# A change to a kernel

A Trainium2 kernel in raw Bass. Each change is traced through the code before it is run; then its result is given, and at the end why.

## The inputs

From the reference program:

~~~python
kernel_name = 'mk_xattn_ffn_d4_seqx_r8_3d54bd'
~~~

The reference program's inputs, by name, type and shape:

~~~text
x: float32 [4, 256, 128]
ctx_1024: float32 [4, 512, 128]
mask_BxS2_bf0: bool [4, 512]
L0_xattn_Wq: float32 [128, 1024]
L0_xattn_bq: float32 [1024]
L0_xattn_Wk: float32 [128, 1024]
L0_xattn_bk: float32 [1024]
L0_xattn_Wv: float32 [128, 1024]
L0_xattn_bv: float32 [1024]
L0_xattn_Wo: float32 [1024, 128]
L0_xattn_bo: float32 [128]
L0_ffn_W_r: float32 [128, 128]
L0_ffn_W_k: float32 [128, 128]
L0_ffn_W_v: float32 [128, 128]
L0_ffn_mu_r: float32 [128]
L0_ffn_mu_k: float32 [128]
L1_xattn_w_query: float32 [128, 16, 64]
L1_xattn_b_query: float32 [16, 1, 64]
L1_xattn_w_value: float32 [128, 16, 64]
L1_xattn_b_value: float32 [16, 1, 64]
L1_xattn_w_key: float32 [128, 16, 64]
L1_xattn_b_key: float32 [16, 1, 64]
L1_xattn_w_projection: float32 [16, 128, 64]
L1_xattn_b_projection: float32 [1, 128]
L1_ffn_g_info: float32 [12, 2, 128]
L1_ffn_W_qkv: float32 [128, 384]
L1_ffn_W_proj: float32 [128, 128]
L1_ffn_b_proj: float32 [128]
L2_ffn_enc_W: float32 [128, 256]
L2_ffn_enc_b: float32 [256]
L2_ffn_s2c_W: float32 [256, 64]
L2_ffn_s2c_b: float32 [64]
L2_ffn_rW1: float32 [64, 64]
L2_ffn_rb1: float32 [64]
L2_ffn_rW2: float32 [64, 8]
L2_ffn_rb2: float32 [8]
L2_ffn_We1: float32 [8, 64, 128]
L2_ffn_be1: float32 [8, 128]
L2_ffn_We2: float32 [8, 128, 64]
L2_ffn_be2: float32 [8, 64]
L2_ffn_c2s_W: float32 [64, 256]
L2_ffn_c2s_b: float32 [256]
L2_ffn_dec_W: float32 [256, 128]
L2_ffn_dec_b: float32 [128]
L2_ffn_ln_g: float32 [128]
L2_ffn_ln_b: float32 [128]
L3_xattn_Wq: float32 [128, 128]
L3_xattn_bq: float32 [128]
L3_xattn_Wk: float32 [128, 128]
L3_xattn_bk: float32 [128]
L3_xattn_Wv: float32 [128, 128]
L3_xattn_bv: float32 [128]
L3_xattn_Wo: float32 [128, 128]
L3_xattn_bo: float32 [128]
L3_ffn_Wg: float32 [128, 8]
L3_ffn_bg: float32 [8]
L3_ffn_W1: float32 [8, 128, 128]
L3_ffn_b1: float32 [8, 128]
L3_ffn_W2: float32 [8, 128, 128]
L3_ffn_b2: float32 [8, 128]
~~~

## The kernel

This version passes the check below. Parts that the changes do not touch are left out, as marked.

~~~python
from contextlib import ExitStack
import concourse.bass as bass
from concourse import mybir
F32 = mybir.dt.float32
BF16 = mybir.dt.bfloat16
U8 = mybir.dt.uint8
U32 = mybir.dt.uint32
ALU = mybir.AluOpType
ACT = mybir.ActivationFunctionType
AX = mybir.AxisListType
ds = bass.ds
P = 128
D = 128
B, L, S2 = 4, 256, 512
TILES = B * L // P
QT = L // P
BIG = 1e30
HALFBANK, BANK = 256, 512
# ... lines 19 to 37 left out
C_ROW = 1181
C_EXIT = 1213
C_ZERO = 1217
C_SENT = 1218
C_STOP = 1219
# ... lines 43 to 49 stand in the diff
SCALE8 = float(D8) ** -0.5
class Kit:
    def __init__(self, nc, stack):
        self.nc, self.stack = nc, stack
        self.local = None
        self.stage_done = self.sem("stage_done")
    def sb(self, name, shape, dt=F32):
        return self.stack.enter_context(self.nc.sbuf_tensor(name, shape, dt))
    def lb(self, name, shape, dt=F32):
        return self.local.enter_context(self.nc.sbuf_tensor(name, shape, dt))
# ... lines 60 to 64 left out
class LayerNorm:
    TPS = (6, 7)
    def __init__(self, k):
        self.k = k
        self.stats = k.sb("ln_stats", [P, TILES, 6])
        self.mv = k.sb("ln_mv", [P, TILES, 2])
        self.std = k.sb("ln_std", [P, TILES])
        self.rstd = k.sb("ln_rstd", [P, TILES])
        self.half = k.sb("ln_minus_half", [P, P])
        self.s_half = k.sem("minus_half_set")
        self.s_stats = k.sem("ln_stats_done")
        self.s_mv = k.sem("ln_mean_var_done")
        self.s_std, self.s_prime = k.sem("ln_std_done"), k.sem("ln_root_primed")
        self.s_rstd = k.sem("ln_rstd_done")
        self.s_y = k.sem("ln_y_done")
        self.s_tps = k.sem("ln_transposed")
        self.s_yT = k.sem("ln_yT_done")
    def scalar_prime(self, act):
        act.activation(self.std[:, 0:1], self.half[:, 0:1], ACT.Sqrt, scale=-1.0).then_inc(self.s_prime, 1)
    def scalar_std(self, act, n):
        act.wait_ge(self.s_prime, n + 1)
        act.wait_ge(self.s_mv, TILES * (n + 1))
        act.activation(self.std[:, :], self.mv[:, :, 1], ACT.Sqrt, bias=self.k.cst[:, C_EPS:C_EPS + 1]).then_inc(self.s_std, 1)
# ... lines 88 to 93 left out
    def vector_norm(self, v, n, src, dst):
        v.wait_ge(self.s_std, n + 1)
        v.reciprocal(self.rstd[:, :], self.std[:, :]).then_inc(self.s_rstd, 1)
        v.wait_ge(self.s_rstd, n + 1)
        v.wait_ge(self.s_mv, TILES * (n + 1))
        for t in range(TILES):
            v.tensor_scalar(dst[:, t, :], src[:, t, :], self.mv[:, t, 0:1], self.rstd[:, t:t + 1],
                            ALU.subtract, ALU.mult).then_inc(self.s_y, 1)
# ... lines 102 to 116 left out
        self.probs = k.lb("wide_probs", [P, QT, 2, S2])
# ... lines 118 to 134 left out
class WideAttention:
    PAIRS, R, HD = B * 8, 8, 64
    S = ((0, 1), (2, 3))
    T, G = (4, 5), (6, 7)
# ... lines 139 to 187 left out
    def tensor(self, pe):
        k, w, PS, ident = self.k, self.w, self.k.PS, self.k.ident
        n_kt = self.most // P
        def product(u):
            kind, n = u
            b, r, bank = n // 8, n % 8, PS[:, self.bank(u), :]
            at = self.uses.index(u)
# ... lines 195 to 234 left out
        def scores(n, qt):
# ... lines 236 to 238 left out
            for h in range(2):
                rows = slice(64 * h, 64 * h + 64)
# ... lines 241 to 275 left out
    def vector(self, v):
        k, w, PS = self.k, self.w, self.k.PS
# ... lines 278 to 287 left out
        def maximum(n, qt):
            v.wait_ge(self.w.sc, 2 * (self.n0 + n) + qt + 1)
            v.tensor_reduce(w.nmax[:, (2 * n + qt) % 4, :], PS[:, self.S[qt][0]:self.S[qt][1] + 1, 0:self.keys(qt)], AX.X, ALU.max,
                            negate=True).then_inc(self.w.mx, 1)
# ... lines 292 to 346 left out
        w, PS = self.w, self.k.PS
# ... lines 348 to 396 left out
        self.loaded, self.w_ps, self.w_sb = s("mix_loaded"), s("mix_w_turned"), s("mix_w_ready")
        self.mixed, self.own = s("mix_mixed"), s("mix_vector")
# ... lines 399 to 406 left out
        PS = self.k.PS
# ... lines 408 to 430 left out
        PS = self.k.PS
# ... lines 432 to 436 left out
        yT = self.k.yT[:, :].rearrange("p (b l) -> p b l", b=B)
# ... lines 438 to 456 left out
        PS = self.k.PS
# ... lines 458 to 463 left out
class NarrowAttention:
    S, T, O, G = (0, 1), (2, 3), (4, 5), (6, 7)
    EXTRA = 2 * D8
    ROWS = EXTRA + 3
# ... lines 468 to 485 left out
        self.loaded, self.padded, self.zeroed = s(n + "weights_loaded"), s(n + "weights_padded"), s(n + "zeroed")
# ... lines 487 to 504 left out
        use = lambda kind, i, n: [(kind, i, n)] if 0 <= n < B else []
# ... lines 506 to 572 left out
    def load(self, sp, wq, wk, wv, wo, bo, bq=None, bk=None, bv=None, mask=None, g=None):
# ... lines 574 to 613 left out
        for rows in (self.clsx.rearrange("p t d -> p (t d)"), self.nmax[:, :, :, :, :].rearrange("p q t g e -> p (q t g e)")):
# ... lines 615 to 618 left out
        for rows in (self.qreg[:, :, :, :].rearrange("p b t m -> p (b t m)"), self.v[:, :, :].rearrange("p b c -> p (b c)")):
            act.copy(rows, zero.to_broadcast((P, rows.shape[1]))).then_inc(self.rows_set, 1)
        act.wait_ge(self.rows_set, 5)
        ones = self.v[:, :, D8::32]
        act.activation(ones, zero.unsqueeze(1).to_broadcast((P, 2, ones.shape[2])), ACT.Copy, bias=1.0).then_inc(self.rows_set, 1)
    def vector_find(self, v):
        cst, x = self.k.cst, self.k.x
# ... lines 626 to 680 left out
    def vector_padding(self, v):
        cst = self.k.cst
        v.wait_ge(self.loaded, self.n_loads)
        for bias, one in ((self.bqp, C_QONE), (self.bkp, C_KONE)):
            v.tensor_tensor(bias[:, :], bias[:, :], cst[:, one:one + 1].to_broadcast((P, 2)), ALU.add).then_inc(self.cls_sb, 1)
        v.tensor_scalar(self.ck[:, :], self.mask[:, :].bitcast(U8), -BIG, None, ALU.mult).then_inc(self.cls_sb, 1)
# ... lines 687 to 691 left out
        PS, cst, x = self.k.PS, self.k.cst, self.k.x
# ... lines 693 to 836 left out
        bank = self.k.PS[:, self.bank(("k", i, b)) if b >= self.first_batches() else self.first_keys(i, b), :]
# ... lines 838 to 843 left out
        PS = self.k.PS
# ... lines 845 to 923 left out
        bank = self.free(pe, ("q", 0, b))
# ... lines 925 to 934 left out
        first = b < self.first_batches()
        bank = self.k.PS[:, self.first_keys(i, b), :] if first else self.free(pe, ("k", i, b))
# ... lines 937 to 942 left out
        at = self.uses.index(u)
# ... lines 944 to 948 left out
        PS = self.k.PS
# ... lines 950 to 960 left out
        first = [PS[:, self.first_keys(i, 0), 0:L] for i in range(2)]
# ... lines 962 to 985 left out
        k, PS, cst, ident = self.k, self.k.PS, self.k.cst, self.k.ident
        pe.wait_ge(k.ln.s_yT, self.yT_in)
        rows = lambda g: slice(32 * g, 32 * g + self.ROWS)
# ... lines 989 to 1180 left out
class Warping:
    LANES, E, H, HAND = 16, 32, 128, 2
    SLOTS = H + HAND * (LANES - 1)
    ROW = E + 2
    FAR, STEEP, EXIT = 1e18, 2.0 ** 60, 1000.0
    KEY_CUTS = tuple(range(0, 145, 16)) + (152, SLOTS)
    CELL_CUTS = (0, 8) + tuple(range(16, 145, 16)) + (SLOTS,)
    def __init__(self, k, norm):
        self.yT_in = 2 * (norm + 1)
        self.k = k
        E, SLOTS, LANES, ROW = self.E, self.SLOTS, self.LANES, self.ROW
# ... lines 1192 to 1196 left out
        self.ones = k.lb("w_ones", [P, E])
# ... lines 1198 to 1209 left out
        self.gated = k.lb("w_gated_keys", [P, 2, E + 1])
# ... lines 1211 to 1222 left out
        self.product, self.d2_done, self.dist_done, self.root_done = s("w_products"), s("w_d2_done"), s("w_clamped"), s("w_root_done")
# ... lines 1224 to 1229 left out
        self.after = {}
# ... lines 1231 to 1249 left out
    def pool_ones(self, pool):
        pool.memset(self.ones[:, :], 1.0).then_inc(self.filled, 1)
    def scalar_fill(self, act):
        act.copy(self.ctxTr[:, :, :].rearrange("p b s -> p (b s)"), self.k.ctxT[:, :, :].rearrange("p b s -> p (b s)")[:, ::-1]).then_inc(self.filled, 1)
        ident, zero = self.k.ident, self.k.cst[:, C_EXIT + 4:C_EXIT + 5]
# ... lines 1255 to 1259 left out
    def tensor_distances(self, pe):
        PS, k, E, H = self.k.PS, self.k, self.E, self.H
        pe.wait_ge(k.ln.s_yT, self.yT_in)
        for h in range(8):
# ... lines 1264 to 1271 left out
            for i in range(4):
                p = 4 * (h % 4) + i
                for b in range(B):
                    if h < 4:
                        rows, cols = k.ctxT[:, b, E * p:E * p + E], k.yT[:, b * L:b * L + H]
                    else:
                        rows, cols = self.ctxTr[:, B - 1 - b, E * p:E * p + E], k.yT[:, b * L + H:b * L + L]
                    mm = pe.matmul(PS[32 * b:32 * b + 32, h % 4, i * H:i * H + H], rows, cols, start=True, stop=True)
            mm.then_inc(self.product, 1)
    def tensor_keys(self, pe):
        PS, R, E, ident = self.k.PS, self.R, self.E, self.k.ident
# ... lines 1283 to 1309 left out
    def tensor_cells(self, pe):
        PS, E = self.k.PS, self.E
        first = len(self.KEY_CUTS) - 1
# ... lines 1313 to 1318 left out
    def tensor_expand(self, pe):
        PS, H = self.k.PS, self.H
        pe.wait_ge(self.mt_done, 2)
        for side, context in ((1, self.ctxR), (0, self.k.ctxP)):
            for p in range(self.LANES):
                first = self.HAND * p
# ... lines 1325 to 1340 left out
        PS, E, signs, cst = self.k.PS, self.E, self.signs, self.k.cst
# ... lines 1342 to 1359 left out
    def scalar_cells(self, act):
        PS, E, G, signs, cst = self.k.PS, self.E, self.G, self.signs, self.k.cst
        first = len(self.KEY_CUTS) - 1
# ... lines 1363 to 1373 left out
        PS, k, LANES = self.k.PS, self.k, self.LANES
# ... lines 1375 to 1400 left out
        E, HAND, SLOTS, R, Dz, Mn, after = self.E, self.HAND, self.SLOTS, self.R, self.Dz, self.Mn, self.after
# ... lines 1402 to 1423 left out
    def vector_cross(self, v):
        E, SLOTS, H, R, G, cst, n = self.E, self.SLOTS, self.H, self.R, self.G, self.k.cst, self.SLOTS - self.H + 1
        side, gap, total, at = (self.fin[:, i, 1:E + 1] for i in range(4))
# ... lines 1427 to 1433 left out
        last, before = self.fin[:, 2, 1:E + 1], self.fin[:, 2, 0:E]
# ... lines 1435 to 1445 left out
        v.tensor_reduce(self.least[:, 1:2], side, AX.X, ALU.max).then_inc(self.cross, 1)
# ... lines 1447 to 1450 left out
        v.tensor_reduce(self.best[:, 0:1], self.least_T[:, 0, :], AX.X, ALU.min).then_inc(self.cross, 1)
        v.wait_ge(self.cross, 15)
        v.scalar_tensor_tensor(total, self.least_T[:, 0, :], self.best[:, 0:1], self.least_T[:, 1, :], ALU.is_equal, ALU.mult).then_inc(self.cross, 1)
        v.wait_ge(self.cross, 16)
        v.tensor_reduce(self.best[:, 1:2], total, AX.X, ALU.max).then_inc(self.cross, 1)
# ... lines 1456 to 1458 left out
        v.tensor_scalar(G[:, SLOTS, 1:E + 1], side, 2 * self.EXIT, None, ALU.mult).then_inc(self.cross, 1)
        v.wait_ge(self.cross, 19)
    def vector_backward(self, v):
        E, HAND, SLOTS, G, gated, after = self.E, self.HAND, self.SLOTS, self.G, self.gated, self.after
        below = list(range(1, 32)) + [0]
        v.wait_ge(self.keyed, len(self.KEY_CUTS) - 1)
        for s in reversed(range(SLOTS)):
            if s < SLOTS - 1:
                v.wait_ge(self.back, after["found", s + 1])
            v.scalar_tensor_tensor(gated[:, s % 2, 1:], G[:, s + 1, 1:E + 1], self.EXIT + 0.5, self.key[:, s, :], ALU.is_gt, ALU.mult).then_inc(self.back, 1)
            if HAND - 1 <= s <= SLOTS - 2:
                v.stream_shuffle(G[:, s + 1 - HAND, E + 1:], G[:, s + 1, 0:1], mask=below).then_inc(self.back, 1)
            v.wait_ge(self.back, after["gate", s])
            v.tensor_tensor_scan(G[:, s, 0:E + 1][:, ::-1], self.step[:, :], gated[:, s % 2, :][:, ::-1], G[:, s, E + 1:], ALU.add, ALU.max).then_inc(self.back, 1)
    def vector_expand(self, v):
        cuts = (self.SLOTS, 96, 0)
        for n, (b, a) in enumerate(zip(cuts, cuts[1:])):
            v.wait_ge(self.keyed, len(self.KEY_CUTS) - 1 + self.CELL_CUTS[::-1].index(a))
            v.transpose(self.MT[:, a:b, :].rearrange("p s l -> p (s l)"), self.MH[:, a:b, :].rearrange("p s e -> p (s e)")).then_inc(self.mt_done, 1)
        x, PS = self.k.x, self.k.PS
        v.wait_ge(self.product, 10)
        v.tensor_tensor(x[:, 0::2, :], x[:, 0::2, :], PS[:, 4:8, 0:D], ALU.add)
        v.wait_ge(self.product, 11)
# ... lines 1482 to 1636 stand in the diff
        def done(ins):
            nonlocal n
            ins.then_inc(self.by_v, 1)
# ... lines 1640 to 1669 stand in the diff
        own()
        done(v.reciprocal(self.row[:, :], self.row[:, :]))
        own()
        done(v.tensor_tensor(self.w[:, :, :], self.top[:, :, 0:2], self.row[:, :].unsqueeze(2).to_broadcast((P, TILES, 2)), ALU.mult))
        own()
        for i in range(2):
            done(v.tensor_tensor(self.gates[:, i, :, :], self.k.cst[:, C_IOTA:C_IOTA + NE].unsqueeze(1).to_broadcast((P, TILES, NE)),
                                 by_e(self.atf[:, :, i]), ALU.is_equal))
        own()
# ... lines 1679 to 1714 stand in the diff
        self.yT_in = 2 * (norm + 1)
        self.k = k
        NE = self.NE
        self.wg, self.bg = k.sb("top_wg", [P, NE]), k.sb("top_bg", [P, NE])
        self.w1, self.b1 = k.sb("top_w1", [P, NE, P]), k.sb("top_b1", [P, NE])
        self.w2, self.b2 = k.sb("top_w2", [P, NE, D]), k.sb("top_b2", [NE, D])
        s = k.sem
        self.loaded = s("top_loaded")
        self.product = s("top_product")
        self.by_v, self.by_a = s("top_vector"), s("top_scalar")
    def place(self):
        k, NE = self.k, self.NE
        self.p = k.lb("top_p", [P, TILES, NE])
        self.row = k.lb("top_row", [P, TILES])
        self.top = k.lb("top_top", [P, TILES, 8])
        self.at = k.lb("top_at", [P, TILES, 8], U32)
# ... lines 1731 to 1735 left out
    def load(self, q, Wg, bg, W1, b1, W2, b2):
        pairs = [(self.wg[:, :], Wg), (self.bg[:, :], bg.unsqueeze(0).to_broadcast((P, self.NE))), (self.w1[:, :, :], W1.rearrange("e h i -> h e i")),
                 (self.b1[:, :], b1.rearrange("e i -> i e")), (self.w2[:, :, :], W2.rearrange("e i h -> i e h")), (self.b2[:, :], b2)]
        for dst, src in pairs:
            q.dma_start(dst, src).then_inc(self.loaded, 16)
        self.n_loads = 16 * len(pairs)
    V_OH = 6 + 2 * TILES + 2
    STEPS = 16
# ... lines 1744 to 1750 left out
    def tensor(self, pe):
        PS, k, NE = self.k.PS, self.k, self.NE
# ... lines 1753 to 1757 left out
        half = lambda f: slice(f * BANK, f * BANK + BANK)
# ... lines 1759 to 1787 left out
    def scalar(self, act):
        PS = self.k.PS
# ... lines 1790 to 1792 left out
        for i in range(self.STEPS):
            act.wait_ge(self.product, self.p_hidden(i))
            act.activation(self.h[:, i % 8, (i // 8) * BANK:(i // 8) * BANK + BANK], PS[:, (3, 6)[i % 2], :], ACT.Gelu,
                           bias=self.b1[:, i % 8:i % 8 + 1]).then_inc(self.by_a, 1)
    def vector(self, v):
        PS, NE = self.k.PS, self.NE
        n = 0
        def done(ins):
            nonlocal n
            ins.then_inc(self.by_v, 1)
            n += 1
        def own():
            v.wait_ge(self.by_v, n)
        by_e = lambda a: a.unsqueeze(2).to_broadcast((P, TILES, NE))
# ... lines 1807 to 1845 left out
def build(nc, a, cst_d, out):
    with ExitStack() as stack:
        k = Kit(nc, stack)
        k.PS = stack.enter_context(nc.psum_tensor("PS", [P, 8, BANK], F32))
        k.cst = k.sb("constants", [P, C_END])
        k.ident = k.cst[:, C_ID:C_ID + P]
        k.x = k.sb("x", [P, TILES, D])
        k.y = k.sb("y", [P, TILES, D])
        k.yT = k.sb("yT", [P, B * L])
# ... lines 1855 to 1857 left out
        k.identb = k.sb("ident_bf16", [P, P], BF16)
        k.trib = k.sb("triangle_bf16", [P, P], BF16)
        k.classb = k.sb("classes_bf16", [3, P], BF16)
        k.ln = LayerNorm(k)
# ... lines 1862 to 1865 left out
        l2f = SpikingMoE(k, 5)
        l3x = NarrowAttention(k, "l3x", 6, by_class=False)
# ... lines 1868 to 1897 left out
        def _(sp):
            sp.dma_start(k.x[:, :, :], a["x"].rearrange("b (t p) d -> p (b t) d", p=P)).then_inc(x_in, 16)
            sp.dma_start(k.cst[:, :], cst_d).then_inc(cst_in, 16)
            ctx = a["ctx_1024"]
            sp.dma_start(ctx_nat[:, :, :], ctx.rearrange("b (t p) d -> p (b t) d", p=P)).then_inc(ctx_in, 16)
# ... lines 1903 to 1906 left out
            bias = lambda n: a["L1_xattn_" + n].rearrange("n o h -> (n o h)")
            l1x.load_qk(sp, wide("w_query"), wide("w_key"), bias("b_query"), bias("b_key"))
            l1x.load_vo(sp, wide("w_value"), bias("b_value"), a["L1_xattn_b_projection"].rearrange("o d -> (o d)"), a["L1_xattn_w_projection"])
            for b in range(B):
                sp.dma_start(k.ctxP[32 * b:32 * b + 32, :, :], ctx[b].rearrange("(p e) d -> e p d", e=32)).then_inc(ctxP_in, 16)
# ... lines 1912 to 1917 left out
            sp.wait_ge(k.stage_done, 4 * 8)
            sp.dma_start(out.rearrange("b (t p) d -> p (b t) d", p=P), k.x[:, :, :]).then_inc(out_done, 16)
            sp.wait_ge(out_done, 16)
        @block.gpsimd
        def _(pool):
            ln = k.ln
            pool.memset(ln.half[:, :], -0.5).then_inc(ln.s_half, 1)
            l3x.pool_zero(pool)
            pool.wait_ge(cst_in, 16)
            pool.tensor_copy(k.identb[:, :], k.ident).then_inc(cast_done, 1)
# ... lines 1928 to 1930 left out
            k.meet(pool, 0)
            k.meet(pool, 1)
            l1f.pool_pad(pool)
            k.meet(pool, 2)
# ... lines 1935 to 1941 stand in the diff
            k.meet(pool, 6)
            k.meet(pool, 7)
        @block.tensor
        def _(pe):
# ... lines 1946 to 1948 left out
            for t in range(B * S2 // P):
                mm = pe.transpose(k.PS[:, t // 4, (t % 4) * P:(t % 4) * P + P], ctx_nat[:, t, :], k.ident)
# ... lines 1951 to 2054 left out
        def _(v):
            ln, x, y = k.ln, k.x, k.y
            v.wait_ge(x_in, 16)
            def norm(n, src=x):
                ln.vector_stats(v, n, src)
                ln.vector_norm(v, n, src, y)
                v.wait_ge(ln.s_y, TILES * (n + 1))
# ... lines 2062 to 2075 left out
            norm(4)
            l2x.vector_distances(v)
            l2x.vector_forward(v)
            l2x.vector_cross(v)
            l2x.vector_backward(v)
# ... lines 2081 to 2091 stand in the diff
            l3x.vector(v)
            k.meet(v, 6)
            norm(8)
            l3f.vector(v)
            k.meet(v, 7)
def constants():
    import numpy as np
    c = np.zeros((P, C_END), dtype=np.float32)
# ... lines 2100 to 2109 left out
    for lane in range(32):
        row, mine = 32 * (lane % 16) + np.arange(32), p % 32 == lane
# ... lines 2112 to 2118 left out
    for row in range(3):
# ... lines 2120 to 2123 left out
    for half in range(2):
        mine = (p % 32 // D8 == half) | (p % 32 // 2 == D8)
        c[mine, C_MASK + half] = SCALE8
        for g in range(4):
            c[mine & (p // 32 == g), C_OWN + 4 * half + g] = SCALE8
    for t in range(4):
        for g in range(4):
            head = 8 * (t // 2) + 2 * g + t % 2
            for i in range(REG):
                row = 32 * t + REG * g + i
                c[row, C_DIAG + D8 * head:C_DIAG + D8 * head + D8] = 1.0
# ... lines 2135 to 2140 stand in the diff
    import concourse.bacc as bacc
    from concourse.bass_utils import run_bass_kernel_spmd
    nc = bacc.Bacc("TRN2", target_bir_lowering=False, num_devices=1)
    arrays, args = {}, {}
    for name, value in inputs.items():
        a = np.ascontiguousarray(value)
        if a.dtype == np.bool_:
            a = a.view(np.uint32)
# ... lines 2149 to 2151 left out
    cst = nc.dram_tensor("constants_dram", arrays["constants_dram"].shape, F32, kind="ExternalInput").ap()
# ... lines 2153 to 2156 left out
~~~

## The check

Each version is built for the chip and then run in the instruction-level simulator with its race detector on. The run must end, and the outputs must be finite and agree with the reference within bounds. A version can fail by a data race, a semaphore race, a deadlock, NaN or inf, wrong values, a read of memory that it has not written, or a refusal by the build. The simulator fills memory that was never written with NaN and refuses most reads of bytes that still belong to an earlier tile.

## Change 1, to the kernel above

~~~diff
--- before.py
+++ after.py
@@ -43,7 +43,8 @@
 C_OTHER = 1220
 C_ROUND = 1221
 C_EPS = 1349
-C_END = 1350
+C_SEL = 1350
+C_END = 1358
 REG = 5
 HEADS8, D8 = 16, 8
 HALF8 = HEADS8 // 2 * D8
@@ -1482,155 +1483,224 @@
         v.tensor_tensor(x[:, 1::2, :], x[:, 1::2, :], PS[:, 0, :].rearrange("p (b d) -> p b d", b=B), ALU.add)
 class SpikingMoE:
     NE, M, H = 8, 64, 256
+    STEPS, AHEAD = 8, 5
+    ACC, GATE = (7, 0), (5, 6)
+    HID = ((1, 2), (3, 4))
+    C2S, DEC = ((1, 2), (4, 1)), ((3, 3), (2, 5))
     def __init__(self, k, norm):
         self.norm = norm
         self.k = k
         NE, M, H = self.NE, self.M, self.H
         self.enc_w, self.enc_b = k.sb("moe_enc_w", [P, H]), k.sb("moe_enc_b", [P, 2])
-        self.s2c_w, self.s2c_b = k.sb("moe_s2c_w", [P, 2, M]), k.sb("moe_s2c_b", [M, 1])
-        self.r1_w, self.r1_b = k.sb("moe_router1_w", [M, 64]), k.sb("moe_router1_b", [64, 1])
-        self.r2_w, self.r2_b = k.sb("moe_router2_w", [64, NE]), k.sb("moe_router2_b", [P, NE])
-        self.e1_w, self.e1_b = k.sb("moe_e1_w", [M, NE, P]), k.sb("moe_e1_b", [P, NE])
-        self.e2_w, self.e2_b = k.sb("moe_e2_w", [P, NE, M]), k.sb("moe_e2_b", [NE, M])
-        self.c2s_w, self.c2s_b = k.sb("moe_c2s_w", [M, H]), k.sb("moe_c2s_b", [P, 2])
-        self.dec_w, self.dec_b = k.sb("moe_dec_w", [P, 2, D]), k.sb("moe_dec_b", [1, D])
+        self.s2c_w, self.s2c_b = k.sb("moe_s2c_w", [P, 2, 2, M]), k.sb("moe_s2c_b", [P, 1])
+        self.r1_w, self.r1_b = k.sb("moe_router1_w", [P, 64]), k.sb("moe_router1_b", [P, 1])
+        self.r2_w, self.r2_b = k.sb("moe_router2_w", [P, NE]), k.sb("moe_router2_b", [P, NE])
+        self.e1_w, self.e1_b = k.sb("moe_e1_w", [P, NE // 2, P]), k.sb("moe_e1_b", [P, NE])
+        self.e2_w, self.e2_b = k.sb("moe_e2_w", [P, NE, M]), k.sb("moe_e2_b", [3 * NE, M])
+        self.c2s_w, self.c2s_b = k.sb("moe_c2s_w", [P, H]), k.sb("moe_c2s_b", [P, 2])
+        self.dec_w, self.dec_b = k.sb("moe_dec_w", [P, 2, D]), k.sb("moe_dec_b", [P, D])
         self.ln_g, self.ln_b = k.sb("moe_ln_g", [P, D]), k.sb("moe_ln_b", [P, D])
         s = k.sem
         self.loaded = s("moe_loaded")
         self.product = s("moe_product")
         self.by_v, self.by_a = s("moe_vector"), s("moe_scalar")
-        self.ones_set = s("moe_ones_set")
-        self.P_ENC, self.P_CONT, self.P_R1, self.P_R2 = 0, 4, 6, 8
-        self.P_E1 = self.P_R2 + 1
-        self.P_GT = self.P_E1 + 16
-        self.P_B2 = self.P_GT + 1
-        self.P_E2 = self.P_B2 + 1
-        self.P_OFT = self.P_E2 + TILES
-        self.P_C2S = self.P_OFT + 2
-        self.P_DEC = self.P_C2S + 4
+        self.sel_set, self.bias_parts = s("moe_selector_set"), s("moe_bias_parts")
+        self.shifted = s("moe_x_shifted")
+        halves = [(f, c) for f in range(2) for c in range(2)]
+        order = [("enc",) + fc for fc in halves] + [("cont", f) for f in range(2)] + ["r1", "r2"]
+        order += [("e1", i) for i in range(self.AHEAD)] + ["gates_turned"]
+        for i in range(self.STEPS):
+            order += [("gate", i, 0), ("gate", i, 1)]
+            order += [("e1", i + self.AHEAD)] if i + self.AHEAD < self.STEPS else []
+            order += [("e2", i - 1)] if i else []
+            order += [("c2s", 0, 0), ("c2s", 0, 1)] if i == 5 else [("dec", 0, 0), ("dec", 0, 1)] if i == 6 else []
+        order += [("e2", 7), ("c2s", 1, 0), ("c2s", 1, 1), ("dec", 1, 0), ("dec", 1, 1)]
+        self.p = {name: n + 1 for n, name in enumerate(order)}
+        order = [("enc",) + fc for fc in halves] + ["tanh", "exp"] + [("relu", i, j) for i in range(self.AHEAD) for j in range(2)]
+        order += ["gates"] + [("relu", i, j) for i in range(self.AHEAD, self.STEPS) for j in range(2)]
+        order += [("of", 0), ("sp", 0, 0), ("sp", 0, 1), ("y", 0, 0), ("of", 1), ("sp", 1, 0), ("sp", 1, 1), ("y", 1, 0), ("y", 1, 1)]
+        self.a = {name: n + 1 for n, name in enumerate(order)}
     def place(self):
         k, NE, M = self.k, self.NE, self.M
-        self.ones = k.lb("moe_ones", [1, P])
+        self.sel = k.lb("moe_selector", [3 * NE, NE, P], BF16)
+        self.e2_parts = k.lb("moe_e2_b_parts", [3 * NE, 3, M], BF16)
+        self.e2_rest = k.lb("moe_e2_b_rest", [3 * NE, M])
         self.encT = k.lb("moe_encT", [P, 2, B * L])
-        self.contT = k.lb("moe_contT", [M, B * L])
-        self.tanhT = k.lb("moe_tanhT", [64, B * L])
-        self.p = k.lb("moe_p", [P, TILES, NE])
+        self.contT = k.lb("moe_contT", [P, B * L])
+        self.tanhT = k.lb("moe_tanhT", [P, BANK])
+        self.probs = k.lb("moe_p", [P, TILES, NE])
         self.row = k.lb("moe_row", [P, TILES])
         self.top = k.lb("moe_top", [P, TILES, 8])
         self.at = k.lb("moe_top_at", [P, TILES, 8], U32)
         self.atf = k.lb("moe_top_at_float", [P, TILES, 2])
         self.w = k.lb("moe_w", [P, TILES, 2])
         self.gates = k.lb("moe_gates", [P, 2, TILES, NE])
-        self.gT = k.lb("moe_gatesT", [NE, B * L])
+        self.parts = k.lb("moe_gate_parts", [P, TILES, 3, NE], BF16)
+        self.gT = k.lb("moe_gatesT", [3 * NE, B * L], BF16)
         self.hT = k.lb("moe_hT", [P, NE, B * L])
-        self.gated = k.lb("moe_gated", [P, 2, NE, M])
-        self.of = k.lb("moe_of", [P, TILES, M])
-        self.ofT = k.lb("moe_ofT", [M, B * L])
+        self.ofT = k.lb("moe_ofT", [P, B * L])
         self.spT = k.lb("moe_spT", [P, 2, B * L])
     def load(self, q, enc_W, enc_b, s2c_W, s2c_b, rW1, rb1, rW2, rb2, We1, be1, We2, be2, c2s_W, c2s_b, dec_W, dec_b, ln_g, ln_b):
         halves = lambda b: b.rearrange("(c p) -> p c", p=P)
-        pairs = [(self.enc_w[:, :], enc_W), (self.enc_b[:, :], halves(enc_b)), (self.s2c_w[:, :, :], s2c_W.rearrange("(c p) m -> p c m", p=P)),
-                 (self.s2c_b[:, :], s2c_b.unsqueeze(1)), (self.r1_w[:, :], rW1), (self.r1_b[:, :], rb1.unsqueeze(1)), (self.r2_w[:, :], rW2),
-                 (self.r2_b[:, :], rb2.unsqueeze(0).to_broadcast((P, self.NE))), (self.e1_w[:, :, :], We1.rearrange("e m h -> m e h")),
+        over = lambda b: b.unsqueeze(0).to_broadcast((P, b.shape[0]))
+        pairs = [(self.enc_w[:, :], enc_W), (self.enc_b[:, :], halves(enc_b)), (self.r2_b[:, :], over(rb2)),
                  (self.e1_b[:, :], be1.rearrange("e h -> h e")), (self.e2_w[:, :, :], We2.rearrange("e h m -> h e m")),
-                 (self.e2_b[:, :], be2), (self.c2s_w[:, :], c2s_W), (self.c2s_b[:, :], halves(c2s_b)),
-                 (self.dec_w[:, :, :], dec_W.rearrange("(c p) d -> p c d", p=P)), (self.dec_b[:, :], dec_b.unsqueeze(0)),
-                 (self.ln_g[:, :], ln_g.unsqueeze(0).to_broadcast((P, D))), (self.ln_b[:, :], ln_b.unsqueeze(0).to_broadcast((P, D)))]
+                 (self.c2s_b[:, :], halves(c2s_b)), (self.dec_w[:, :, :], dec_W.rearrange("(c p) d -> p c d", p=P)),
+                 (self.dec_b[:, :], over(dec_b)), (self.ln_g[:, :], over(ln_g)), (self.ln_b[:, :], over(ln_b))]
+        for h in range(2):
+            rows = slice(64 * h, 64 * h + 64)
+            pairs += [(self.s2c_w[:, :, h, :], s2c_W.rearrange("(c p) m -> p c m", p=P)), (self.s2c_b[rows, :], s2c_b.unsqueeze(1)),
+                      (self.r1_w[rows, :], rW1), (self.r1_b[rows, :], rb1.unsqueeze(1)), (self.r2_w[rows, :], rW2),
+                      (self.e1_w[rows, :, :], We1.rearrange("(p h) m x -> h m p x", h=2)[h]), (self.c2s_w[rows, :], c2s_W)]
+        for i in range(3):
+            pairs += [(self.e2_b[i * self.NE:(i + 1) * self.NE, :], be2)]
         for dst, src in pairs:
             q.dma_start(dst, src).then_inc(self.loaded, 16)
         self.n_loads = 16 * len(pairs)
-    def pool_ones(self, pool):
-        pool.memset(self.ones[:, :], 1.0).then_inc(self.ones_set, 1)
     def tensor(self, pe):
         PS, k, NE, M = self.k.PS, self.k, self.NE, self.M
+        half = lambda f: slice(f * BANK, f * BANK + BANK)
+        rows = lambda h: slice(64 * h, 64 * h + 64)
         pe.wait_ge(self.loaded, self.n_loads)
         for f in range(2):
             pe.wait_ge(k.ln.s_yT, 2 * self.norm + f + 1)
             for c in range(2):
-                pe.matmul(PS[:, 2 * f + c, :], self.enc_w[:, c * P:c * P + P], k.yT[:, f * BANK:f * BANK + BANK],
-                          start=True, stop=True).then_inc(self.product, 1)
+                pe.matmul(PS[:, 2 * f + c, :], self.enc_w[:, c * P:c * P + P], k.yT[:, half(f)], start=True, stop=True).then_inc(self.product, 1)
         for f in range(2):
-            pe.wait_ge(self.by_a, 2 * f + 2)
+            pe.wait_ge(self.by_a, self.a["enc", f, 1])
             for c in range(2):
-                mm = pe.matmul(PS[0:M, 4 + f, :], self.s2c_w[:, c, :], self.encT[:, c, f * BANK:f * BANK + BANK], start=(c == 0), stop=(c == 1))
+                mm = pe.matmul(PS[:, 4 + f, :], self.s2c_w[:, c, :, :].rearrange("p h m -> p (h m)"), self.encT[:, c, half(f)],
+                               start=(c == 0), stop=(c == 1))
             mm.then_inc(self.product, 1)
         for f in range(2):
             pe.wait_ge(self.by_v, f + 1)
-            pe.matmul(PS[0:64, 6 + f, :], self.r1_w[:, :], self.contT[:, f * BANK:f * BANK + BANK], start=True, stop=True).then_inc(self.product, 1)
-        pe.wait_ge(self.by_a, 6)
+            mm = pe.matmul(PS[rows(f), 6, :], self.r1_w[rows(f), :], self.contT[rows(f), half(f)], start=True, stop=True)
+        mm.then_inc(self.product, 1)
+        pe.wait_ge(self.by_a, self.a["tanh"])
+        for t in range(4):
+            for f in range(2):
+                mm = pe.matmul(PS[:, self.ACC[1 - f], t * NE:t * NE + NE], self.tanhT[rows(f), t * P:t * P + P], self.r2_w[rows(f), :],
+                               start=True, stop=True)
+        mm.then_inc(self.product, 1)
+        def hidden(i):
+            f, p = i // 4, i % 4
+            if i >= 2:
+                pe.wait_ge(self.by_a, self.a["relu", i - 2, 1])
+            for j in range(2):
+                mm = pe.matmul(PS[:, self.HID[i % 2][j], :], self.e1_w[rows(j), p, :], self.contT[rows(j), half(f)], start=True, stop=True)
+            mm.then_inc(self.product, 1)
+        def gate(i):
+            f, p = i // 4, i % 4
+            for j in range(2):
+                if i:
+                    pe.wait_ge(self.by_v, self.gated(i - 1, j))
+                pe.matmul(PS[:, self.GATE[j], :], self.sel[:, 2 * p + j, :], self.gT[:, half(f)], start=True, stop=True).then_inc(self.product, 1)
+        def second(i):
+            f, p = i // 4, i % 4
+            for j in range(2):
+                pe.wait_ge(self.by_v, self.gated(i, j))
+                mm = pe.matmul(PS[rows(j), self.ACC[f], :], self.e2_w[:, 2 * p + j, :], self.hT[:, 2 * p + j, half(f)],
+                               start=(j == 1 and p == 0), stop=(p == 3))
+            mm.then_inc(self.product, 1)
+        def to_spikes(f):
+            pe.wait_ge(self.by_a, self.a["of", f])
+            for c in range(2):
+                pe.matmul(PS[:, self.C2S[f][c], :], self.c2s_w[:, c * P:c * P + P], self.ofT[:, half(f)], start=True, stop=True).then_inc(self.product, 1)
+        def decode(f):
+            pe.wait_ge(self.by_a, self.a["sp", f, 1])
+            for t in range(4):
+                for c in range(2):
+                    mm = pe.matmul(PS[:, self.DEC[f][t // 2], t * P:t * P + P], self.spT[:, c, (4 * f + t) * P:(4 * f + t + 1) * P],
+                                   self.dec_w[:, c, :], start=(c == 0), stop=(c == 1))
+                if t % 2:
+                    mm.then_inc(self.product, 1)
+        pe.wait_ge(self.by_v, 3)
+        for i in range(self.AHEAD):
+            hidden(i)
+        pe.wait_ge(self.by_v, self.V_PARTS)
         for t in range(TILES):
-            mm = pe.matmul(PS[:, 0, t * NE:t * NE + NE], self.tanhT[:, t * P:t * P + P], self.r2_w[:, :], start=True, stop=True)
+            mm = pe.matmul(PS[0:3 * NE, self.GATE[t // 4], (t % 4) * P:(t % 4) * P + P],
+                           self.parts[:, t, :, :].rearrange("p i e -> p (i e)"), k.identb[:, :], start=True, stop=True)
         mm.then_inc(self.product, 1)
-        for i in range(16):
-            e, f = i // 2, i % 2
-            if i >= 4:
-                if f:
-                    pe.wait_ge(self.by_v, self.V_E1 + (i - 4) // 2 + 1)
-                else:
-                    pe.wait_ge(self.by_a, 7 + (i - 4) // 2 + 1)
-            pe.matmul(PS[:, 1 + i % 4, :], self.e1_w[:, e, :], self.contT[:, f * BANK:f * BANK + BANK], start=True, stop=True).then_inc(self.product, 1)
-        for t in range(TILES):
-            mm = pe.transpose(PS[0:NE, 6 + t // 4, (t % 4) * P:(t % 4) * P + P], self.gates[:, 0, t, :], k.ident)
-        mm.then_inc(self.product, 1)
-        pe.wait_ge(self.by_a, 16)
-        for t in range(TILES):
-            mm = pe.matmul(PS[:, 7, t * M:t * M + M], self.gT[:, t * P:t * P + P], self.e2_b[:, :], start=True, stop=True)
-        mm.then_inc(self.product, 1)
-        pe.wait_ge(self.by_v, self.V_E1 + 8)
-        pe.wait_ge(self.ones_set, 1)
-        for t in range(TILES):
-            if t >= 2:
-                pe.wait_ge(self.by_v, self.V_E2 + 2 * (t - 2) + (t - 2) // 4 + 1)
-            bank = PS[:, 5 + t % 2, :]
-            for e in range(NE):
-                mm = pe.matmul(bank[:, e * M:e * M + M], self.hT[:, e, t * P:t * P + P], self.e2_w[:, e, :], start=True, stop=True)
-            mm.then_inc(self.product, 1)
+        pe.wait_ge(self.by_a, self.a["gates"])
+        pe.wait_ge(self.by_v, self.V_PARTS + 1)
+        pe.wait_ge(self.sel_set, 1)
+        pe.wait_ge(self.bias_parts, 5)
         for f in range(2):
-            pe.wait_ge(self.by_v, self.V_E2 + 9 * (f + 1))
-            for t in range(4 * f, 4 * f + 4):
-                mm = pe.transpose(PS[0:M, 1 + f, (t % 4) * P:(t % 4) * P + P], self.of[:, t, :], k.ident)
-            mm.then_inc(self.product, 1)
-        for f in range(2):
-            pe.wait_ge(self.by_v, self.V_OFT + f + 1)
-            for c in range(2):
-                pe.matmul(PS[:, (3, 4, 5, 6)[2 * f + c], :], self.c2s_w[:, c * P:c * P + P], self.ofT[:, f * BANK:f * BANK + BANK],
-                          start=True, stop=True).then_inc(self.product, 1)
-        for f in range(2):
-            pe.wait_ge(self.by_a, 16 + 2 * f + 2)
-            for t in range(4 * f, 4 * f + 4):
-                out = PS[:, (7, 0)[f], (t % 4) * P:(t % 4) * P + P]
-                pe.matmul(out, self.ones[:, :], self.dec_b[:, :], start=True, stop=False)
-                for c in range(2):
-                    mm = pe.matmul(out, self.spT[:, c, t * P:t * P + P], self.dec_w[:, c, :], start=False, stop=(c == 1))
-            mm.then_inc(self.product, 1)
-    V_E1 = 2 + 15 + 2 * TILES
-    V_E2 = V_E1 + 8
-    V_OFT = V_E2 + 2 * TILES + 2
+            for i in range(3):
+                pe.matmul(PS[0:M, self.ACC[f], :], self.e2_parts[:, i, :], self.gT[:, half(f)], start=(i == 0), stop=False)
+        for i in range(self.STEPS):
+            gate(i)
+            if i + self.AHEAD < self.STEPS:
+                hidden(i + self.AHEAD)
+            if i:
+                second(i - 1)
+            if i == 5:
+                to_spikes(0)
+            if i == 6:
+                decode(0)
+        second(7)
+        to_spikes(1)
+        decode(1)
+    V_PARTS = 3 + 14 + 2 * TILES + 5
+    V_GATED = V_PARTS + 1
+    V_OF = V_GATED + 2 * 8 + 1
+    V_END = V_OF + 2
+    def gated(self, i, j):
+        return self.V_GATED + 2 * i + j + 1 + (i == 7)
     def scalar(self, act):
         PS, k = self.k.PS, self.k
-        halves = lambda f: slice(f * BANK, f * BANK + BANK)
+        half = lambda f: slice(f * BANK, f * BANK + BANK)
         act.wait_ge(self.loaded, self.n_loads)
+        act.copy(self.sel[:, :, :], k.cst[0:3 * self.NE, C_SEL:C_SEL + self.NE].unsqueeze(2).to_broadcast((3 * self.NE, self.NE, P))).then_inc(self.sel_set, 1)
         for f in range(2):
             for c in range(2):
-                act.wait_ge(self.product, 2 * f + c + 1)
-                act.activation(self.encT[:, c, halves(f)], PS[:, 2 * f + c, :], ACT.Sigmoid, bias=self.enc_b[:, c:c + 1]).then_inc(self.by_a, 1)
-        for f in range(2):
-            act.wait_ge(self.product, self.P_R1 + f + 1)
-            act.activation(self.tanhT[:, halves(f)], PS[0:64, 6 + f, :], ACT.Tanh, bias=self.r1_b[:, 0:1]).then_inc(self.by_a, 1)
+                act.wait_ge(self.product, self.p["enc", f, c])
+                act.activation(self.encT[:, c, half(f)], PS[:, 2 * f + c, :], ACT.Sigmoid, bias=self.enc_b[:, c:c + 1]).then_inc(self.by_a, 1)
+        act.wait_ge(self.product, self.p["r1"])
+        act.activation(self.tanhT[:, :], PS[:, 6, :], ACT.Tanh, bias=self.r1_b[:, 0:1]).then_inc(self.by_a, 1)
         act.wait_ge(self.by_v, 5)
-        act.activation(self.p[:, :, :], self.p[:, :, :], ACT.Exp).then_inc(self.by_a, 1)
-        for i in range(0, 16, 2):
-            act.wait_ge(self.product, self.P_E1 + i + 1)
-            act.activation(self.hT[:, i // 2, halves(0)], PS[:, 1 + i % 4, :], ACT.Relu, bias=self.e1_b[:, i // 2:i // 2 + 1]).then_inc(self.by_a, 1)
-        act.wait_ge(self.product, self.P_GT + 1)
-        act.copy(self.gT[:, :].rearrange("p (f c) -> p f c", f=2), PS[0:self.NE, 6:8, :]).then_inc(self.by_a, 1)
-        for f in range(2):
+        act.activation(self.probs[:, :, :], self.probs[:, :, :], ACT.Exp).then_inc(self.by_a, 1)
+        def relu(i):
+            f, p = i // 4, i % 4
+            act.wait_ge(self.product, self.p["e1", i])
+            for j in range(2):
+                e = 2 * p + j
+                act.activation(self.hT[:, e, half(f)], PS[:, self.HID[i % 2][j], :], ACT.Relu, bias=self.e1_b[:, e:e + 1]).then_inc(self.by_a, 1)
+        def spikes(f):
             for c in range(2):
-                act.wait_ge(self.product, self.P_C2S + 2 * f + c + 1)
-                act.activation(self.spT[:, c, halves(f)], PS[:, (3, 4, 5, 6)[2 * f + c], :], ACT.Sigmoid, bias=self.c2s_b[:, c:c + 1]).then_inc(self.by_a, 1)
-        for f in range(2):
-            act.wait_ge(self.product, self.P_DEC + f + 1)
-            act.activation(k.y[:, 4 * f:4 * f + 4, :], PS[:, (7, 0)[f], :].rearrange("p (t d) -> p t d", t=4), ACT.Sigmoid).then_inc(self.by_a, 1)
+                act.wait_ge(self.product, self.p["c2s", f, c])
+                act.activation(self.spT[:, c, half(f)], PS[:, self.C2S[f][c], :], ACT.Sigmoid, bias=self.c2s_b[:, c:c + 1]).then_inc(self.by_a, 1)
+        for i in range(self.AHEAD):
+            relu(i)
+        act.wait_ge(self.product, self.p["gates_turned"])
+        act.copy(self.gT[:, half(0)], PS[0:3 * self.NE, self.GATE[0], :]).then_inc(self.by_a, 1)
+        for i in range(self.AHEAD, self.STEPS):
+            relu(i)
+        act.wait_ge(self.product, self.p["e2", 3])
+        act.copy(self.ofT[:, half(0)], PS[:, self.ACC[0], :]).then_inc(self.by_a, 1)
+        spikes(0)
+        act.wait_ge(self.by_v, self.V_GATED + 2 * 7 + 1)
+        act.activation(k.y[:, 0:4, :], k.y[:, 0:4, :], ACT.Sigmoid).then_inc(self.by_a, 1)
+        act.wait_ge(self.product, self.p["e2", 7])
+        act.copy(self.ofT[:, half(1)], PS[:, self.ACC[1], :]).then_inc(self.by_a, 1)
+        spikes(1)
+        for i in range(2):
+            act.wait_ge(self.by_v, self.V_OF + i + 1)
+            act.activation(k.y[:, 4 + 2 * i:6 + 2 * i, :], k.y[:, 4 + 2 * i:6 + 2 * i, :], ACT.Sigmoid).then_inc(self.by_a, 1)
+    def vector_early(self, v):
+        parts, rest = self.e2_parts, self.e2_rest
+        v.wait_ge(self.loaded, self.n_loads)
+        v.tensor_copy(parts[:, 0, :], self.e2_b[:, :]).then_inc(self.bias_parts, 1)
+        v.tensor_tensor(self.k.x[:, :, :], self.k.x[:, :, :], self.ln_b[:, :].unsqueeze(1).to_broadcast((P, TILES, D)), ALU.add).then_inc(self.shifted, 1)
+        v.wait_ge(self.bias_parts, 1)
+        v.tensor_tensor(rest[:, :], self.e2_b[:, :], parts[:, 0, :], ALU.subtract).then_inc(self.bias_parts, 1)
+        v.wait_ge(self.bias_parts, 2)
+        v.tensor_copy(parts[:, 1, :], rest[:, :]).then_inc(self.bias_parts, 1)
+        v.wait_ge(self.bias_parts, 3)
+        v.tensor_tensor(rest[:, :], rest[:, :], parts[:, 1, :], ALU.subtract).then_inc(self.bias_parts, 1)
+        v.wait_ge(self.bias_parts, 4)
+        v.tensor_copy(parts[:, 2, :], rest[:, :]).then_inc(self.bias_parts, 1)
     def vector(self, v):
         PS, NE, M = self.k.PS, self.NE, self.M
         n = 0
@@ -1640,30 +1710,30 @@
             n += 1
         def own():
             v.wait_ge(self.by_v, n)
-        v.wait_ge(self.loaded, self.n_loads)
         for f in range(2):
-            v.wait_ge(self.product, self.P_CONT + f + 1)
-            done(v.tensor_scalar(self.contT[:, f * BANK:f * BANK + BANK], PS[0:M, 4 + f, :], self.s2c_b[:, 0:1], None, ALU.add))
+            v.wait_ge(self.product, self.p["cont", f])
+            done(v.tensor_scalar(self.contT[:, f * BANK:f * BANK + BANK], PS[:, 4 + f, :], self.s2c_b[:, 0:1], None, ALU.add))
         by_e = lambda a: a.unsqueeze(2).to_broadcast((P, TILES, NE))
-        v.wait_ge(self.product, self.P_R2 + 1)
-        done(v.tensor_tensor(self.p[:, :, :], PS[:, 0, 0:TILES * NE].rearrange("p (t e) -> p t e", e=NE),
-                             self.r2_b[:, :].unsqueeze(1).to_broadcast((P, TILES, NE)), ALU.add))
-        own()
-        done(v.tensor_reduce(self.row[:, :], self.p[:, :, :], AX.X, ALU.max, negate=True))
-        own()
-        done(v.tensor_tensor(self.p[:, :, :], self.p[:, :, :], by_e(self.row[:, :]), ALU.add))
-        v.wait_ge(self.by_a, 7)
-        done(v.tensor_reduce(self.row[:, :], self.p[:, :, :], AX.X, ALU.add))
+        p = self.probs
+        v.wait_ge(self.product, self.p["r2"])
+        done(v.tensor_tensor(p[:, :, :].rearrange("p (f t) e -> p f t e", f=2), PS[:, self.ACC[1]::self.ACC[0], 0:4 * NE].rearrange("p f (t e) -> p f t e", e=NE),
+                             self.r2_b[:, :].unsqueeze(1).unsqueeze(1).to_broadcast((P, 2, 4, NE)), ALU.add))
+        own()
+        done(v.tensor_reduce(self.row[:, :], p[:, :, :], AX.X, ALU.max, negate=True))
+        own()
+        done(v.tensor_tensor(p[:, :, :], p[:, :, :], by_e(self.row[:, :]), ALU.add))
+        v.wait_ge(self.by_a, self.a["exp"])
+        done(v.tensor_reduce(self.row[:, :], p[:, :, :], AX.X, ALU.add))
         own()
         done(v.reciprocal(self.row[:, :], self.row[:, :]))
         own()
-        done(v.tensor_tensor(self.p[:, :, :], self.p[:, :, :], by_e(self.row[:, :]), ALU.mult))
+        done(v.tensor_tensor(p[:, :, :], p[:, :, :], by_e(self.row[:, :]), ALU.mult))
         own()
         for t in range(TILES):
-            done(v.max(self.top[:, t, :], self.p[:, t, :]))
+            done(v.max(self.top[:, t, :], p[:, t, :]))
         own()
         for t in range(TILES):
-            done(v.max_index(self.at[:, t, :], self.top[:, t, :], self.p[:, t, :]))
+            done(v.max_index(self.at[:, t, :], self.top[:, t, :], p[:, t, :]))
         own()
         done(v.tensor_copy(self.atf[:, :, :], self.at[:, :, 0:2]))
         done(v.tensor_tensor(self.row[:, :], self.top[:, :, 0], self.top[:, :, 1], ALU.add))
@@ -1679,36 +1749,59 @@
         for i in range(2):
             done(v.tensor_tensor(self.gates[:, i, :, :], self.gates[:, i, :, :], by_e(self.w[:, :, i]), ALU.mult))
         own()
-        done(v.tensor_tensor(self.gates[:, 0, :, :], self.gates[:, 0, :, :], self.gates[:, 1, :, :], ALU.add))
-        own()
-        assert n == self.V_E1
-        for i in range(1, 16, 2):
-            v.wait_ge(self.product, self.P_E1 + i + 1)
-            done(v.tensor_scalar(self.hT[:, i // 2, BANK:2 * BANK], PS[:, 1 + i % 4, :], self.e1_b[:, i // 2:i // 2 + 1], 0.0, ALU.add, ALU.max))
-        assert n == self.V_E2
+        gates = self.gates[:, 0, :, :]
+        done(v.tensor_tensor(gates, gates, self.gates[:, 1, :, :], ALU.add))
+        own()
+        done(v.tensor_copy(self.parts[:, :, 0, :], gates))
+        own()
+        done(v.tensor_tensor(gates, gates, self.parts[:, :, 0, :], ALU.subtract))
+        own()
+        done(v.tensor_copy(self.parts[:, :, 1, :], gates))
+        own()
+        done(v.tensor_tensor(gates, gates, self.parts[:, :, 1, :], ALU.subtract))
+        own()
+        done(v.tensor_copy(self.parts[:, :, 2, :], gates))
+        assert n == self.V_PARTS, n
+        v.wait_ge(self.product, self.p["gates_turned"])
+        done(v.tensor_copy(self.gT[:, BANK:2 * BANK], PS[0:3 * NE, self.GATE[1], :]))
+        def decoded(t, bank):
+            done(v.tensor_tensor(self.k.y[:, t:t + 2, :], PS[:, bank, (t % 4) * P:(t % 4) * P + 2 * P].rearrange("p (t d) -> p t d", t=2),
+                                 self.dec_b[:, :].unsqueeze(1).to_broadcast((P, 2, D)), ALU.add))
+        assert n == self.V_GATED
+        for i in range(self.STEPS):
+            if i == 7:
+                v.wait_ge(self.product, self.p["dec", 0, 1])
+                done(v.tensor_tensor(self.k.y[:, 0:4, :], PS[:, self.DEC[0][0], :].rearrange("p (t d) -> p t d", t=4),
+                                     self.dec_b[:, :].unsqueeze(1).to_broadcast((P, 4, D)), ALU.add))
+            f, pair = i // 4, i % 4
+            for j in range(2):
+                h = self.hT[:, 2 * pair + j, f * BANK:f * BANK + BANK]
+                v.wait_ge(self.by_a, self.a["relu", i, j])
+                v.wait_ge(self.product, self.p["gate", i, j])
+                done(v.tensor_tensor(h, h, PS[:, self.GATE[j], :], ALU.mult))
+        assert n == self.V_OF
+        for i in range(2):
+            v.wait_ge(self.product, self.p["dec", 1, i])
+            decoded(4 + 2 * i, self.DEC[1][i])
+    def vector_norm(self, v, n):
+        k, ln = self.k, self.k.ln
         for t in range(TILES):
-            v.wait_ge(self.product, self.P_E2 + t + 1)
-            done(v.tensor_tensor(self.gated[:, t % 2, :, :], PS[:, 5 + t % 2, :].rearrange("p (e m) -> p e m", e=NE),
-                                 self.gates[:, 0, t, :].unsqueeze(2).to_broadcast((P, NE, M)), ALU.mult))
-            own()
-            done(v.tensor_reduce(self.of[:, t, :], self.gated[:, t % 2, :, :].rearrange("p e m -> p m e"), AX.X, ALU.add))
-            if t % 4 == 3:
-                own()
-                half = self.of[:, t - 3:t + 1, :]
-                done(v.tensor_tensor(half, half, PS[:, 7, (t - 3) * M:(t + 1) * M].rearrange("p (t m) -> p t m", t=4), ALU.add))
-        for f in range(2):
-            v.wait_ge(self.product, self.P_OFT + f + 1)
-            done(v.tensor_copy(self.ofT[:, f * BANK:f * BANK + BANK], PS[0:M, 1 + f, :]))
-    def vector_add(self, v):
-        k = self.k
-        tiles = lambda a: a[:, :].unsqueeze(1).to_broadcast((P, TILES, D))
-        first = self.V_OFT + 2
-        v.wait_ge(k.ln.s_y, TILES * (self.norm + 2))
-        v.tensor_tensor(k.y[:, :, :], k.y[:, :, :], tiles(self.ln_g), ALU.mult).then_inc(self.by_v, 1)
-        v.wait_ge(self.by_v, first + 1)
-        v.tensor_tensor(k.y[:, :, :], k.y[:, :, :], tiles(self.ln_b), ALU.add).then_inc(self.by_v, 1)
-        v.wait_ge(self.by_v, first + 2)
-        v.tensor_tensor(k.x[:, :, :], k.x[:, :, :], k.y[:, :, :], ALU.add)
+            if t in (0, 4, 6):
+                v.wait_ge(self.by_a, self.a["y", t // 4, t % 4 // 2])
+            v.bn_stats(ln.stats[:, t, :], k.y[:, t, :]).then_inc(ln.s_stats, 1)
+        for t in range(TILES):
+            v.wait_ge(ln.s_stats, TILES * n + t + 1)
+            v.bn_aggr(ln.mv[:, t, :], ln.stats[:, t, :]).then_inc(ln.s_mv, 1)
+        for t in range(TILES):
+            v.wait_ge(ln.s_mv, TILES * n + t + 1)
+            v.scalar_tensor_tensor(k.y[:, t, :], k.y[:, t, :], ln.mv[:, t, 0:1], self.ln_g[:, :], ALU.subtract, ALU.mult).then_inc(ln.s_y, 1)
+        v.wait_ge(ln.s_std, n + 1)
+        v.reciprocal(ln.rstd[:, :], ln.std[:, :]).then_inc(ln.s_rstd, 1)
+        v.wait_ge(ln.s_rstd, n + 1)
+        v.wait_ge(self.shifted, 1)
+        for t in range(TILES):
+            v.wait_ge(ln.s_y, TILES * n + t + 1)
+            v.scalar_tensor_tensor(k.x[:, t, :], k.y[:, t, :], ln.rstd[:, t:t + 1], k.x[:, t, :], ALU.mult, ALU.add)
 class TopOneMoE:
     NE = 8
     def __init__(self, k, norm):
@@ -1935,7 +2028,6 @@
             k.meet(pool, 3)
             l2x.pool_ones(pool)
             k.meet(pool, 4)
-            l2f.pool_ones(pool)
             l3x.pool_pad(pool)
             l3x.pool_rows(pool)
             k.meet(pool, 5)
@@ -2081,11 +2173,10 @@
             l2x.vector_expand(v)
             k.meet(v, 4)
             norm(5)
+            l2f.vector_early(v)
+            l3x.vector_padding(v)
             l2f.vector(v)
-            l3x.vector_padding(v)
-            v.wait_ge(l2f.by_a, 22)
-            norm(6, y)
-            l2f.vector_add(v)
+            l2f.vector_norm(v, 6)
             k.meet(v, 5)
             norm(7)
             l3x.vector_first(v)
@@ -2135,6 +2226,8 @@
                 c[row, C_SUM + i] = 0.5
     c[:, C_HALF:C_HALF + P] = np.diag(np.where(p < REG, 0.5, 1.0))
     c[0:2, C_ONE:C_ONE + P] = 1.0
+    for i in range(3):
+        c[8 * i:8 * i + 8, C_SEL:C_SEL + 8] = np.eye(8)
     return c
 def kernel(**inputs):
     import numpy as np
~~~

### Trace

1. Hunks in order.
   - Constants: `C_SEL = 1350`, `C_END = 1358`.
   - `__init__`: weights held twice over partition halves, semaphores `sel_set`, `bias_parts`, `shifted` in place of `ones_set`, and dictionaries `self.p` and `self.a` of counts.
   - `place`: new `sel`, `e2_parts`, `e2_rest`, `parts`, bf16 `gT`; `ones`, `gated`, `of` go.
   - `load`: 27 DMAs. `tensor`, `scalar`, `vector`: new pipeline over banks 0 to 7. `vector_early` and `vector_norm` are new.
   - Blocks: pool's `pool_ones` call goes, `vector_padding` moves up, and `norm(6, y)` and `vector_add` go. `constants` fills three identities.

2. Space. Permanent: `s2c_w` +512 B, `e1_w` 4096 to 2048, constants +32. Local: `sel` +2048, `e2_parts` +384, `e2_rest` +256, `parts` +384; `tanhT` -2048, `gT` -2048, `gated` -4096, `of` -2048, `ones` -512. The sum falls. Semaphores grow by two; the total is in lines left out.

3. Loads. Ten pairs, 2 x 7, and 3 give 27, so `n_loads` = 432. `We1.rearrange("(p h) m x -> h m p x", h=2)[h]` is [64, 4, 128], matching `e1_w[rows, :, :]`; rows half j, pair p hold expert 2p+j. `s2c_w[:, :, h, :]` duplicates columns, so `contT` holds the same 64 rows twice, and `s2c_b` is loaded in both halves. `e2_b` covers 24 rows.

4. Product counts. PE increments: enc 1-4, cont 5-6, r1 7 (outside the loop), r2 8, hidden 0..4 9-13, gates 14. Then per step two gates, hidden(i+5) for i < 3, second(i-1), with c2s at i=5 and dec at i=6. The list in `__init__` has the same order. `decode` increments at t=1 and t=3, two as listed.

5. Scalar counts: enc 1-4, tanh 5, exp 6, relu 7-16, gates 17, relu 18-23, of0 24, sp 25-26, y 27, of1 28, sp 29-30, y 31-32. The code issues in that order, and `sel` uses its own semaphore.

6. Vector counts: cont 1-2, add 3, reduce 4, add 5 (exp waits 5), reduce 6, reciprocal 7, mult 8, max 9-16, index 17-24, 25, 26, 27, 28, gates 29-30 and 31-32, sum 33, parts 34-38. `V_PARTS` = 3+14+16+5 = 38. The gT copy is 39 = `V_GATED`. Steps 0..6 take 40-53, the decode add is 54, step 7 is 55-56. `gated(7, 1)` = 39+14+1+1+1 = 56 = `V_OF`. Scalar's wait of 39+14+1 = 54 is the decode add. Asserts hold.

7. Could the pipeline lock? hidden(5) at i=0 waits relu(3,1), ahead of scalar's gates copy. hidden(7) at i=2 waits relu(5,1), behind that copy, which needs only product 14. At i=5 `to_spikes(0)` waits of0 = 24, needing relu(7) (hidden at i=2) and e2 3 (i=4). At i=6 `decode(0)` waits sp 26, fed by c2s from i=5. Vector at i=7 waits dec(0,1), issued at i=6 before gate(7). PE's last waits, 55 and 56, need only gate 7 and relu 7. Scalar's y(0) waits 54, which is reached. No cycle.

8. Banks. hidden(0) writes 1,2 after by_v 3, which is past enc reads (PE waited tanh). hidden(1) writes 3,4; bank 4's reader was by_v 1. r2 writes 0 and 7; vector reads `0::7`, banks 0 and 7, f=0 in bank 0 since `ACC[1 - f]` is 0 for f=0. Gates turn into 5,6 after by_v 38. Scalar copies 5 while vector copies 6; PE waits for both before gate(0). `gate(i)` waits `gated(i - 1, j)`.

9. Late reuse. C2S[0] = 1,2 after relu(6); DEC[0] = 3 after relu(7); C2S[1] = 4,1 with wait 28, past sp(0) at 26; DEC[1] = 2 past 26, and 5 past gated(7,0), waited in `second(7)`. `decoded(6, 5)` reads columns 256 on, where t=2,3 wrote. Each reuse has a wait.

10. Written bits. Bias starts bank ACC[f] on partitions 0-63. `second` for j=0 never starts and adds; j=1, p=0 starts on 64-127. Does that clear the bias rows? The Trainium skill's PSUM page limits the clearing to the bank times the quadrants written, so 0-63 keep their bits. The halves are summed by the doubled `c2s_w` over K=128. Several starts in bank 3 touch finished groups only; data survives.

11. r1 sends row tiles 0 and 64 into bank 6, partitions 0-63 and 64-127, unordered between them. The Trainium skill's PSUM page gives the measured error for one bank and one quadrant, while quoting AWS that different row tiles may not share a bank at one time. The quadrants here differ. This stays a risk. r2 and hidden give the two row tiles different banks.

12. Selector. `sel[:, e, :]` is 1 in rows 8i+e, so the product is the three gate parts summed, about fp32. `parts` order is (i e), matching. Bias uses 3 x 3 parts, complete. `sel`, `e2_parts`, `gT` are awaited by `sel_set`, `bias_parts` 5, 17 and 39. `identb` is cast by pool before the first meets. Both matmul operands are bf16.

13. r2 add: output and PSUM views have three free dims (2, 4, 8); only one input is PSUM. The multiplication of `h` also takes one PSUM input. Bf16 copies land in SBUF.

14. Norm. `vector_early` shifts x after norm(5) awaited all `s_y`, so no read of x is pending. Its chain waits 1, 2, 3, 4 in turn. `vector_norm` waits y counts 27, 31, 32, then s_stats, s_mv, s_std 7, s_rstd 7, `shifted`, and s_y 48+t+1. (y-mean)*g*rstd + x + b equals the old form. Norm 6 adds 8 to `s_y` and `s_mv` as before. The last x writes precede `meet`, whose body is left out; the old last write was uncounted too, but `meet` decides.

15. Moved `vector_padding` waits only `self.loaded`; the loads' own waits are left out. It formerly preceded meet 5 as well, and no printed line makes l3x loads depend on `l2f.vector`. Vector's dropped `loaded` wait is taken in `vector_early`.

16. Weighing: every count, bank and wait closes on the printed lines. The riskiest new accesses are the mixed-quadrant accumulation in ACC, closed by `start=(j == 1 and p == 0)` on `rows(1)` only, and r1's shared bank 6, where the outputs occupy different quadrants. The forecast is a pass.

Verdict before the run: it passes the check (chance of passing: 77 in 100).

### Result

The version passed the check. It also gave the right result on a Trainium2 chip.

## Why change 1 passed

A near version failed with a data race:

~~~text
PsumBankConflict: PSUM bank conflict (core 0): Activation READ(PS) and the earlier DVE READ(PS) both use PSUM bank 0, partitions 0-31, and nothing orders them: the earlier instruction is DVE instruction #2116 and engine Activation is only synchronized with DVE instructions through #2115.
Prior Instruction I-11036 : DVE TensorCopy wait:S[moe_product]>=45 out=[dt.float32@moe_ofT_set+768:[[1024, 128], [1, 256]]] in=[dt.float32@PS_set+256:[[4096, 128], [1, 256]]]  update:S[moe_vector]++1
Current Instruction I-7115 : ACT TensorCopy wait:S[moe_product]>=45 out=[dt.float32@moe_ofT_set+512:[[1024, 128], [1, 256]]] in=[dt.float32@PS_set:[[4096, 128], [1, 256]]]  update:S[moe_scalar]++1
~~~

From that version to this one:

~~~diff
--- before.py
+++ after.py
@@ -1605,6 +1605,4 @@
         def to_spikes(f):
             pe.wait_ge(self.by_a, self.a["of", f])
-            if f:
-                pe.wait_ge(self.by_v, self.V_OF)
             for c in range(2):
                 pe.matmul(PS[:, self.C2S[f][c], :], self.c2s_w[:, c * P:c * P + P], self.ofT[:, half(f)], start=True, stop=True).then_inc(self.product, 1)
@@ -1647,5 +1645,5 @@
     V_PARTS = 3 + 14 + 2 * TILES + 5
     V_GATED = V_PARTS + 1
-    V_OF = V_GATED + 2 * 8 + 2
+    V_OF = V_GATED + 2 * 8 + 1
     V_END = V_OF + 2
     def gated(self, i, j):
@@ -1686,5 +1684,5 @@
         act.activation(k.y[:, 0:4, :], k.y[:, 0:4, :], ACT.Sigmoid).then_inc(self.by_a, 1)
         act.wait_ge(self.product, self.p["e2", 7])
-        act.copy(self.ofT[:, BANK:BANK + BANK // 2], PS[:, self.ACC[1], 0:BANK // 2]).then_inc(self.by_a, 1)
+        act.copy(self.ofT[:, half(1)], PS[:, self.ACC[1], :]).then_inc(self.by_a, 1)
         spikes(1)
         for i in range(2):
@@ -1782,6 +1780,4 @@
                 v.wait_ge(self.product, self.p["gate", i, j])
                 done(v.tensor_tensor(h, h, PS[:, self.GATE[j], :], ALU.mult))
-        v.wait_ge(self.product, self.p["e2", 7])
-        done(v.tensor_copy(self.ofT[:, BANK + BANK // 2:], PS[:, self.ACC[1], BANK // 2:]))
         assert n == self.V_OF
         for i in range(2):
~~~

The easiest place to break is the emptying of PSUM bank `ACC[1]` = 0 after the last `second(7)`. Here one engine reads it: `act.copy(self.ofT[:, half(1)], PS[:, self.ACC[1], :])`, behind `act.wait_ge(self.product, self.p["e2", 7])`, which counts to 45.

The near version split that read. Scalar copied columns below `BANK // 2`. Vector ran `v.tensor_copy(self.ofT[:, BANK + BANK // 2:], PS[:, self.ACC[1], BANK // 2:])`. Both waited only for product 45, so nothing ordered them. The message names exactly this pair: I-11036 on DVE and I-7115 on ACT, both with `S[moe_product]>=45`, bank 0, with Activation synchronized only through DVE #2115 while the other read is #2116.

The columns are disjoint, and both accesses are reads, yet they conflict. The message reports this as a bank conflict. The Trainium skill's PSUM page gives the same rule by bank and quadrant, reads against reads included.

The near version's PE wait on `V_OF` ordered only the later matmuls, not the two copies. With the Vector copy gone, `V_OF` is 39 + 16 + 1 = 56. The other shared moment is safe: the two gate copies read different banks, 5 and 6.

The trace in hindsight. The forecast was right. Steps 4 to 9 carried it, with counts that recount correctly; step 4's order, continued, puts e2 7 at product 45, a number the trace never states. Step 9 says "Each reuse has a wait" but never lists who reads bank 0 after `second(7)`, the place where the near version failed.

Step 7 is false in "PE's last waits, 55 and 56": those are its last `by_v` waits; `to_spikes(1)` and `decode(1)` then wait `by_a` 28 and 30, which Scalar reaches.

Step 11's doubt about two row tiles in bank 6 brought no failure in the simulator, and the chip gave the right result; that is no proof for every timing. Steps 2, 14 and 15 leaned on left-out lines (semaphore total, `meet`, l3x loads); the pass shows no failure there.

To carry over. When a PSUM evacuation is given to Scalar or Vector, or split between them, list every reader of each bank and quadrant: two engines awaiting only the same matmul count, with no wait that orders one after the other, are unordered, and disjoint columns do not separate them.
